# Pipelined transformer block: layer norms, windowed attention, low-rank squared-ReLU feed-forward

A Trainium2 kernel in raw Bass, and a series of changes to it. Each change is traced through the code, then its result is given.

`prepare` builds scaled and split weights, masks and identities, and `steps` then walks 32 steps of 256 rows, four steps to a sequence. One iteration has 32 slots; it runs the attention of step t, the norm and most projections of step t + 1, and the output projection and feed-forward of step t - 1. Each engine has its own instruction stream: PE does the matmuls and transposes, ACT the exponentials and copies, DVE the masked scores and evacuations, Pool the residuals and low halves, and SP the DMAs. Queries and keys pass from `qk32` through `qkp` into `Q3` and the two-step ring `K3` by DMA. Counting semaphores order the engines and the reuse of each buffer.

## The inputs

The reference program's inputs, by name, type and shape:

~~~text
L0_attn_x: float32 [8, 1024, 512]
L0_attn_Wq: float32 [512, 512]
L0_attn_bq: float32 [512]
L0_attn_Wk: float32 [512, 512]
L0_attn_bk: float32 [512]
L0_attn_Wv: float32 [512, 512]
L0_attn_bv: float32 [512]
L0_attn_Wo: float32 [512, 512]
L0_attn_bo: float32 [512]
L0_ffn_fast_b: float32 [16, 16]
L0_ffn_w_fc: float32 [2048, 512]
L0_ffn_w_proj: float32 [512, 2048]
L0_ffn_u: float32 [2048, 16]
L0_ffn_v: float32 [16, 512]
L0_ffn_gate: float32 []
~~~

## The kernel

This version passes the check below. Parts that the changes do not touch are left out, as marked.

~~~python
from contextlib import ExitStack
import concourse.bass as bass
from concourse import mybir
P = 128
BATCH, SEQ, D = 8, 1024, 512
HEADS, HD = 16, 32
HIDDEN, RANK = 2048, 16
WINDOW = 256
STEP = 256
TILES = STEP // P
PER_SEQ = SEQ // STEP
NSTEP = BATCH * PER_SEQ
KD = D // P
KH = HIDDEN // P
GROUP = P // HD
NGROUP = HEADS // GROUP
SLOTS = NGROUP * TILES * GROUP
NKC = WINDOW // P + 1
WIN = NKC * P
RING = 2 * STEP
ST = 3 * HD
LR = 6 * RANK
EPS = 1e-5
XS = 2.0 ** 11
NEG = -1e38
F32, F16, BF16, U32 = mybir.dt.float32, mybir.dt.float16, mybir.dt.bfloat16, mybir.dt.uint32
ALU, ACT, AX = mybir.AluOpType, mybir.ActivationFunctionType, mybir.AxisListType
RADD, RMAX = bass.bass_isa.ReduceOp.add, bass.bass_isa.ReduceOp.max
QK_SLOT = {1: 3, 12: 0, 16: 1, 25: 2}
XT_SLOT = {3: 0, 5: 1}
V_SLOT = {7: 0, 10: 1}
WO_SLOT = {6: 0, 8: 1}
X2_SLOT = {11: 0, 13: 1}
Z_SLOT = 15
FF1_SLOT = {17 + m: m for m in range(KH // 2)}
FF2_SLOT = {25 + n: n for n in range(2 * TILES)}
A_STATS, A_NORM = {0: 0, 2: 1}, {1: 0, 3: 1}
Y_NORM, B_STATS, B_NORM = {8: 0, 10: 1}, {9: 0, 11: 1}, {10: 0, 12: 1}
LAG_T, LAG_PV = 2, 3
LAG_RB, LAG_O, LAG_OT = 1, 4, 5
def need(eng, sem, value):
    if isinstance(value, int) and value <= 0:
        return
    eng.wait_ge(sem, value)
def settled_wait(eng, consts, sem, value):
    if not isinstance(value, int):
        value = eng.to_reg(value)
    eng.wait_ge(consts, 1)
    eng.wait_ge(sem, value)
class Iteration:
    def __init__(self, t, p, first=False, last=False, before=False, after=False,
                 last2=False):
        self.t, self.p = t, p
        self.has_next = not (last or after)
        self.has_now = not (before or after)
        self.has_prev = not (before or first)
        self.has_next2 = self.has_next and not last2
        self.before = before
def run_iterations(eng, body):
    body(Iteration(-1, PER_SEQ - 1, before=True))
    body(Iteration(0, 0, first=True))
# ... lines 62 to 68 left out
    body(Iteration(NSTEP, 0, after=True))
def lagged(it, slot, lag):
    j = slot - lag
    if j >= 0:
        return it.has_now, it.t, it.p, j
    return it.has_prev, it.t - 1, (it.p - 1) % PER_SEQ, j + SLOTS
def block_of(j):
    return j // (TILES * GROUP), j // GROUP % TILES, j % GROUP
def key_chunks(p, qc):
    c = p * TILES + qc
    return [(i, c - NKC + 1 + i) for i in range(NKC) if c - NKC + 1 + i >= 0]
def prepare(nc, A, W):
    with ExitStack() as ctx:
        def sb(name, shape, dt):
            return ctx.enter_context(nc.sbuf_tensor(name, shape, dt))
        def sem(name):
            return ctx.enter_context(nc.semaphore(name))
# ... lines 86 to 118 left out
        ps = [ctx.enter_context(nc.psum_tensor(f"pp{i}", [P, 512], F32)) for i in range(4)]
# ... lines 120 to 137 left out
        NPIECE = len(order)
        def piece(n):
            return stage[n % 3][:, :]
        @block.sync
        def _(sp):
            sp.dma_start(u_in[:], A["u"].rearrange("(m p) r -> p m r", p=P)).then_inc(s_small, 16)
            sp.dma_start(v_in[:], A["v"]).then_inc(s_small, 16)
            with nc.allow_non_contiguous_dma(reason="256 words"):
                sp.dma_start(fbT[:], A["fast_b"].rearrange("a r -> r a")).then_inc(s_small, 16)
                sp.dma_start(bqk[:, 0, :], A["bq"].rearrange("(c p) -> p c", p=P)).then_inc(s_small, 16)
                sp.dma_start(bqk[:, 1, :], A["bk"].rearrange("(c p) -> p c", p=P)).then_inc(s_small, 16)
            sp.dma_start(gate[:], A["gate"].rearrange("(a b) -> a b", a=1).to_broadcast([P, 1])).then_inc(s_small, 16)
            sp.dma_start(W["bv"][:], A["bv"].rearrange("(a d) -> a d", a=1).to_broadcast([P, D])).then_inc(s_small, 16)
            sp.dma_start(W["bo"][:], A["bo"].rearrange("(a d) -> a d", a=1).to_broadcast([P, D])).then_inc(s_small, 16)
            for n in range(NPIECE):
                if n >= 3:
                    m = n - 3
                    sp.wait_ge(*((s_stage_free, m + 1) if m < 4 else (s_hi_done, m - 3)))
                a = src[order[n]]
                d = piece(n).rearrange("p (c i) -> p c i", c=a.shape[1])
                sp.dma_start(d, a).then_inc(loaded[n % 3], 16)
        @block.gpsimd
        def _(g):
            g.memset(W["idf"][:], 0.0)
            g.memset(W["mask"][:], 0.0)
            g.memset(W["nhalf"][:], -0.5).then_inc(W["consts"], 1)
            g.memset(W["zsel"][:], -1.0)
            g.memset(pow_ex[:], 0.5).then_inc(s_pool, 1)
            g.wait_ge(s_pool, 1)
            g.affine_select(out=W["idf"][:], in_=W["idf"][:], compare_op=ALU.not_equal, fill=1.0, base=0,
                            pattern=[[-1, P]], channel_multiplier=1)
            m0, m2 = W["mask"][:, 0:P], W["mask"][:, WIN - P:WIN]
            g.affine_select(out=m0, in_=m0, compare_op=ALU.is_gt, fill=NEG, base=0,
                            pattern=[[1, P]], channel_multiplier=-1)
            g.affine_select(out=m2, in_=m2, compare_op=ALU.is_ge, fill=NEG, base=0,
                            pattern=[[-1, P]], channel_multiplier=1)
            for col, group in ((0, 3), (1, 5)):
                zs = W["zsel"][:, col:col + 1]
                last = g.affine_select(out=zs, in_=zs, compare_op=ALU.is_ge, fill=0.0, base=-group * RANK,
                                       pattern=[[0, 1]], channel_multiplier=1)
            last.then_inc(s_pool, 1)
            g.wait_ge(s_pool, 2)
            g.tensor_copy(W["idh"][:], W["idf"][:])
            g.tensor_copy(W["idb"][:], W["idf"][:]).then_inc(s_pool, 1)
            g.wait_ge(s_red, 1)
            g.partition_all_reduce(redA[:, 0:9], red[:, 0:9], P, RMAX).then_inc(s_red_all, 1)
            g.wait_ge(s_red, 2)
            g.partition_all_reduce(vss[:, 1:2], vss[:, 0:1], P, RADD).then_inc(s_red_all, 1)
            g.wait_ge(s_bounds, 1)
            g.tensor_tensor(pow_out[:], pow_in[:], pow_ex[:], ALU.pow).then_inc(s_red_all, 1)
# ... lines 188 to 237 left out
        def _(act):
            for w in range(4):
                act.wait_ge(s_scaled, w + 1)
                if w >= 2:
                    act.wait_ge(s_pt, len(jobs) - 16 + 4 * (w - 1))
                act.activation(s_hi[w % 2][:], piece(12 + w), ACT.Copy).then_inc(s_act_hi, 1)
        @block.vector
        def _(v):
            count = {}
            def then(ins, sem=dch):
                count[sem.name] = count.get(sem.name, 0) + 1
                ins.then_inc(sem, 1)
                v.wait_ge(sem, count[sem.name])
            def evacuate(n0, n1):
                for n in range(n0, n1):
                    job, b = jobs[n], ps[n % 4]
                    bh = b[:, :].bitcast(F16)
                    v.wait_ge(s_pt, n + 1)
                    if job == "vp":
                        ins = v.tensor_copy(vp[:].rearrange("p k c -> p (k c)"), b[:, 0:KD * LR])
                    elif job == "s2":
                        ins = v.tensor_copy(W["s2"][:], b[:, :])
                    elif job[0] == "t1":
                        m = 4 * job[1] + 2 * job[2]
                        ins = v.tensor_copy(W["t1"][:, :, m * P:(m + 2) * P],
                                            bh.rearrange("p (k c) -> p k c", k=KD))
                    elif job[0] == "t2":
                        _, c, h = job
                        ins = v.tensor_copy(W["t2"][:, 8 * h:8 * h + 8, c * P:(c + 1) * P],
                                            bh.rearrange("p (m c) -> p m c", m=8))
                    elif job[0] == "u":
                        h = job[1]
                        ins = v.tensor_copy(W["u"][:, 8 * h * P:(8 * h + 8) * P], b[0:LR, :].bitcast(BF16))
                    else:
                        _, w, c = job
                        ins = v.tensor_copy(
                            W["w"][:, w].rearrange("p a k o -> p (a k) o")[:, :, c * P:(c + 1) * P],
                            bh.rearrange("p (g c) -> p g c", g=2 * KD))
                    ins.then_inc(s_pe, 1)
# ... lines 277 to 335 left out
            v.tensor_tensor(c[:, 9:10], p2[:, 8:9], p2[:, 8:9], ALU.mult)
            v.tensor_scalar(c[:, 10:11], inv[:, 7:8], 2.0 ** 14, None, ALU.mult)
            v.tensor_scalar(c[:, 11:12], p2[:, 7:8], 2.0 ** -14, gate[:, 0:1], ALU.mult, ALU.mult)
            v.reciprocal(fac[:], s1[:])
            then(v.tensor_tensor(c[:, 4:5], p2[:, 6:7], p2[:, 3:4], ALU.mult))
            v.tensor_scalar(c[:, 0:3], c[:, 0:3], 1.0 / XS, None, ALU.mult)
            v.tensor_scalar(c[:, 3:4], c[:, 3:4], -(float(HD) ** -0.5) * 2.0 ** -28, None, ALU.mult)
            v.tensor_scalar(c[:, 4:5], c[:, 4:5], 2.0 ** -28, None, ALU.mult)
            v.tensor_scalar(W["bqs"][:, 0, :], bqk[:, 0, :], c[:, 5:6], None, ALU.mult)
            v.tensor_scalar(W["bqs"][:, 1, :], bqk[:, 1, :], c[:, 6:7], None, ALU.mult)
            v.tensor_scalar(W["bv"][:], W["bv"][:], c[:, 7:8], None, ALU.mult)
            v.tensor_scalar(W["c1"][:], s1[:], c[:, 8:9], None, ALU.mult)
            v.tensor_scalar(fac[:], fac[:], c[:, 11:12], None, ALU.mult)
            then(v.tensor_scalar(vp[:], vp[:], c[:, 10:11], None, ALU.mult))
            evacuate(13, 17)
            v.tensor_scalar(s2c[:], s2[:], c[:, 9:10], 2.0 ** -12, ALU.mult, ALU.mult).then_inc(s_red, 1)
            then(v.tensor_copy(W["v"][:, 0], vp[:]))
            v.tensor_tensor(W["v"][:, 1], vp[:], W["v"][:, 0], ALU.subtract)
            then(v.tensor_tensor(u_sc[:], u_in[:],
                                 fac[:].rearrange("p (m o) -> p m o", o=1).to_broadcast([P, KH, RANK]), ALU.mult))
            then(v.tensor_copy(u_part[:, 0], u_sc[:]))
            then(v.tensor_tensor(u_r[:], u_sc[:], u_part[:, 0], ALU.subtract))
            then(v.tensor_copy(u_part[:, 1], u_r[:]))
            then(v.tensor_tensor(u_part[:, 2], u_r[:], u_part[:, 1], ALU.subtract))
            for g, part in enumerate((0, 1, 2, 0, 1, 0)):
                last = v.tensor_copy(u_stack[:, :, g * RANK:(g + 1) * RANK], u_part[:, part])
            last.then_inc(s_red, 1)
            evacuate(17, 20)
            for w in range(4):
# ... lines 365 to 369 left out
                v.wait_ge(s_act_hi, w + 1)
                v.tensor_tensor(s_lo[w % 2][:], piece(n), s_hi[w % 2][:], ALU.subtract).then_inc(s_hi_done, 1)
            evacuate(28, 36)
def steps(nc, A, W, out):
    with ExitStack() as ctx:
        def sb(name, shape, dt):
            return ctx.enter_context(nc.sbuf_tensor(name, shape, dt))
        def bank(name):
            return ctx.enter_context(nc.psum_tensor(name, [P, 512], F32))
        def sem(name):
            return ctx.enter_context(nc.semaphore(name))
        xa = sb("xa", [P, TILES, D], F32)
        xn = sb("xn", [P, D], F32)
        xh, xl = sb("xh", [P, D], F16), sb("xl", [P, D], F16)
        xT = sb("xT", [P, 2, KD, STEP], F16)
        qk32 = sb("qk32", [P, 2, STEP], F32)
        qkp = sb("qkp", [P, 2, 2, STEP], F16)
        Q3 = sb("Q3", [ST, HEADS, STEP], F16)
        K3 = sb("K3", [ST, HEADS, RING], F16)
        V = sb("V", [P, SEQ // P, D], F32)
        NSM, NPT = 4, 8
        Sm = sb("Sm", [P, NSM, WIN], F32)
        nmax = sb("nmax", [P, 8], F32)
        sums = sb("sums", [P, 2, TILES, GROUP], F32)
        PTs = sb("PTs", [P, NPT, WIN], F32)
        rb = sb("rb", [P, TILES, GROUP, HD], F32)
        Rs = sb("Rs", [P, STEP], F32)
        o32 = sb("o32", [P, STEP], F32)
        OT = sb("OT", [P, 2, NGROUP, STEP], F16)
        xr = sb("xr", [P, TILES, D], F32)
        yb = sb("yb", [P, D], F32)
        x1 = sb("x1", [P, TILES, D], F32)
# ... lines 402 to 406 left out
        r32, sq32 = sb("r32", [P, 2 * STEP], F32), sb("sq32", [P, 2 * STEP], F32)
        r2 = sb("r2", [P, 2, KH, STEP], F16)
        yc = sb("yc", [P, TILES, D], F32)
        lnst = sb("lnst", [P, 4, 6], F32)
        lnmv = sb("lnmv", [P, 4, 2], F32)
        lnve = sb("lnve", [P, 4, 1], F32)
        lnrs = sb("lnrs", [P, 4, 2], F32)
        Sb = [bank("S0"), bank("S1")]
        PTb, Ob = bank("PTb"), bank("Ob")
        Fb = [bank("F0"), bank("F1")]
        Ab, Cb = bank("Ab"), bank("Cb")
        names = """xa_in0 xa_in1 a_st a_mv a_ve a_rs a_xn a_xh a_xl
            A_full A_free  qk_hi_done qk_lo_done stacked0 stacked1 stacked2 stacked3
            S_full S_done S_exp T_full PT_copied_act PT_copied_dve PT_used rb_done O_full Rs_done o32_done
            OT_hi OT_lo
            xr_in0 xr_in1 y_done y_st y_mv y_ve y_rs y_n x1_done b_st b_mv b_ve b_rs b_xn b_xh b_xl
            C_full C_free z_hi z_r1 z_mid z_done F_full0 F_full1 F_free0 F_free1 relu_done r2_hi r2_sq r2_lo
            c_y c_st c_mv c_ve c_rs c_n c_out stored0 stored1""".split()
        M = {n: sem(n) for n in names}
        def copied(eng, t, j):
            need(eng, M["PT_copied_dve" if j % 2 else "PT_copied_act"], t * (SLOTS // 2) + j // 2 + 1)
        NA = 8
        NC = 5
        NF = 5
        def xrow(ap, t, i):
            if isinstance(t, int):
                r0 = t * STEP + i * P
                return ap[r0:r0 + P, :]
            return ap[bass.ds(t * STEP + i * P, P), :]
        block = ctx.enter_context(nc.Block())
        @block.sync
        def _(sp):
            def load_x(t, i):
                need(sp, M["a_xn"], (t - 1) * TILES + i + 1)
                sp.dma_start(xa[:, i, :], xrow(A["x"], t, i)).then_inc(M[f"xa_in{i}"], 16)
            def stack(t, p, hg):
                slot = (p * TILES % (RING // P)) * P
                sp.wait_ge(M["qk_hi_done"], t * NGROUP + hg + 1)
                sp.wait_ge(M["qk_lo_done"], t * NGROUP + hg + 1)
                for r in range(GROUP):
                    h, rows = hg * GROUP + r, slice(r * HD, (r + 1) * HD)
                    for term, (qpart, kpart) in enumerate(((0, 0), (0, 1), (1, 0))):
                        dst = slice(term * HD, (term + 1) * HD)
                        sp.dma_start(Q3[dst, h, :], qkp[rows, qpart, 0, :]).then_inc(M[f"stacked{hg}"], 16)
                        sp.dma_start(K3[dst, h, slot:slot + STEP],
                                     qkp[rows, kpart, 1, :]).then_inc(M[f"stacked{hg}"], 16)
            def body(it):
                if it.before:
                    for i in range(TILES):
                        load_x(0, i)
                for s in range(SLOTS):
                    if s - 2 in QK_SLOT:
                        hg = QK_SLOT[s - 2]
                        if hg == 3 and it.has_now:
                            stack(it.t, it.p, hg)
                        if hg != 3 and it.has_next:
                            stack(it.t + 1, (it.p + 1) % PER_SEQ, hg)
                    if s == 4 and it.has_prev:
                        for i in range(TILES):
                            need(sp, M["x1_done"], (it.t - 2) * TILES + i + 1)
                            sp.dma_start(xr[:, i, :], xrow(A["x"], it.t - 1, i)).then_inc(M[f"xr_in{i}"], 16)
                    if s == 5 and it.has_next2:
                        for i in range(TILES):
                            load_x(it.t + 2, i)
                if it.has_prev:
                    for i in range(TILES):
                        sp.wait_ge(M["c_out"], (it.t - 1) * TILES + i + 1)
                        sp.dma_start(xrow(out, it.t - 1, i), yc[:, i, :]).then_inc(M[f"stored{i}"], 16)
            run_iterations(sp, body)
            for i in range(TILES):
                sp.wait_ge(M[f"stored{i}"], 16 * NSTEP)
        @block.tensor
        def _(pe):
            def scores(t, p, j):
                hg, qc, r = block_of(j)
                h = hg * GROUP + r
                if qc == 0 and r == 0:
                    pe.wait_ge(M[f"stacked{hg}"], (t + 1) * 6 * GROUP * 16)
                need(pe, M["S_done"], t * SLOTS + j - 1)
                kc = key_chunks(p, qc)
                runs = []
                for place, c in kc:
                    if runs and (c % (RING // P)) == runs[-1][1] + runs[-1][2]:
                        runs[-1][2] += 1
                    else:
                        runs.append([place, c % (RING // P), 1])
                for place, slot, n in runs:
                    mm = pe.matmul(Sb[j % 2][:, place * P:(place + n) * P], Q3[:, h, qc * P:(qc + 1) * P],
                                   K3[:, h, slot * P:(slot + n) * P], start=True, stop=True,
                                   skip_group_check=True)
                mm.then_inc(M["S_full"], 1)
            def transposes(t, p, j):
                hg, qc, r = block_of(j)
                pe.wait_ge(M["S_exp"], t * SLOTS + j + 1)
                copied(pe, t, j - 1)
                for place, _ in key_chunks(p, qc):
# ... lines 503 to 505 left out
            def weighted_values(t, p, g):
# ... lines 507 to 509 left out
                if qc == 0:
                    need(pe, M["o32_done"], t * NGROUP + hg)
                pe.wait_ge(M["A_free"], t * NA + 2 + qc + 1)
                kc = key_chunks(p, qc)
                for n, (place, c) in enumerate(kc):
# ... lines 515 to 521 left out
            def reciprocal_rows(t, hg):
                pe.wait_ge(M["rb_done"], t * NGROUP + hg + 1)
                for qc in range(TILES):
                    mm = pe.transpose(Ob[:, STEP + qc * P:STEP + (qc + 1) * P],
# ... lines 526 to 535 left out
            def a_transposes(t, i):
# ... lines 537 to 540 left out
                for part, x in enumerate((xh, xl)):
                    for k in range(KD):
                        mm = pe.transpose(bh[:, (part * KD + k) * P:(part * KD + k + 1) * P],
                                          x[:, k * P:(k + 1) * P], W["idh"][:])
                mm.then_inc(M["A_full"], 1)
            def values(t, i):
                need(pe, M["A_free"], t * NA + 2 + i)
                mm = product3(Ab[:, :], lambda a, k: xT[:, a, k, i * P:(i + 1) * P],
                              lambda a, k: W["w"][:, 2, a, k, :])
                mm.then_inc(M["A_full"], 1)
            def queries_keys(t, hg):
                need(pe, M["A_free"], t * NA + 4 + hg)
                for w in range(2):
                    mm = product3(Ab[:, w * STEP:(w + 1) * STEP],
                                  lambda a, k: W["w"][:, w, a, k, hg * P:(hg + 1) * P],
                                  lambda a, k: xT[:, a, k, :])
                mm.then_inc(M["A_full"], 1)
            def out_projection(t, i):
                need(pe, M["C_free"], t * (NC - 1) + i)
                need(pe, M["z_r1"], t) if i == 0 else None
                pe.wait_ge(M["OT_hi"], (t + 1) * NGROUP)
                pe.wait_ge(M["OT_lo"], (t + 1) * NGROUP)
                mm = product3(Cb[:, :], lambda a, k: OT[:, a, k, i * P:(i + 1) * P],
                              lambda a, k: W["w"][:, 3, a, k, :])
# ... lines 565 to 575 left out
            def low_rank(t):
                need(pe, M["C_free"], (t + 1) * (NC - 1))
                mm = product3(Cb[0:LR, 0:STEP], lambda a, k: W["v"][:, a, k, :], lambda a, k: x2T[:, a, k, :])
                mm.then_inc(M["C_full"], 1)
# ... lines 580 to 594 left out
            def ff_out(t, n):
# ... lines 596 to 598 left out
                if i == 0:
                    pe.wait_ge(M["r2_lo"], t * (KH // 2) + (q + 1) * KH // 4)
                    pe.wait_ge(M["r2_hi"], t * (KH // 2) + (q + 1) * KH // 4)
                for m in range(q * KH // 2, (q + 1) * KH // 2):
                    for part in range(2):
# ... lines 604 to 608 left out
            def body(it):
                nxt, now, prev = it.has_next, it.has_now, it.has_prev
                for s in range(SLOTS):
                    if now:
                        scores(it.t, it.p, s)
                    ok, t, p, j = lagged(it, s, LAG_T)
                    if ok:
                        transposes(t, p, j)
                    ok, t, p, j = lagged(it, s, LAG_PV)
                    if ok and j % GROUP == GROUP - 1:
                        weighted_values(t, p, j // GROUP)
                        if j // GROUP % TILES == TILES - 1:
                            reciprocal_rows(t, j // GROUP // TILES)
                    if s in XT_SLOT and nxt:
                        a_transposes(it.t + 1, XT_SLOT[s])
                    if s in V_SLOT and nxt:
                        values(it.t + 1, V_SLOT[s])
                    if s in QK_SLOT and (now if QK_SLOT[s] == 3 else nxt):
                        queries_keys(it.t if QK_SLOT[s] == 3 else it.t + 1, QK_SLOT[s])
                    if prev:
                        if s in WO_SLOT:
                            out_projection(it.t - 1, WO_SLOT[s])
                        if s in X2_SLOT:
                            c_transposes(it.t - 1, X2_SLOT[s])
                        if s == Z_SLOT:
                            low_rank(it.t - 1)
                        if s in FF1_SLOT:
                            hidden(it.t - 1, FF1_SLOT[s])
                        if s in FF2_SLOT:
                            ff_out(it.t - 1, FF2_SLOT[s])
            run_iterations(pe, body)
        @block.scalar
        def _(act):
            def exponentials(t, p, j):
                hg, qc, r = block_of(j)
                c0 = key_chunks(p, qc)[0][0] * P
                act.wait_ge(M["S_done"], t * SLOTS + j + 1)
                blk = Sm[:, j % NSM, c0:WIN]
                act.activation(blk, blk, ACT.Exp, bias=nmax[:, j % 8:j % 8 + 1], scale=-1.0,
                               accum_out=sums[:, hg % 2, qc, r:r + 1]).then_inc(M["S_exp"], 1)
            def copy_transposed(t, p, j):
                c0 = key_chunks(p, block_of(j)[1])[0][0] * P
                act.wait_ge(M["T_full"], t * SLOTS + j + 1)
                need(act, M["PT_used"], t * (SLOTS // GROUP) + (j - NPT) // GROUP + 1)
                act.activation(PTs[:, j % NPT, c0:WIN], PTb[:, c0:WIN], ACT.Copy).then_inc(M["PT_copied_act"], 1)
            def sum_rows(t, hg):
                act.wait_ge(M["O_full"], t * NGROUP + hg + 1)
                need(act, M["o32_done"], t * NGROUP + hg)
                act.activation(Rs[:], Ob[:, STEP:2 * STEP], ACT.Copy).then_inc(M["Rs_done"], 1)
            def out_hi(t, hg):
                act.wait_ge(M["o32_done"], t * NGROUP + hg + 1)
                need(act, M["C_full"], (t - 1) * NC + 2)
                act.activation(OT[:, 0, hg, :], o32[:], ACT.Copy).then_inc(M["OT_hi"], 1)
            def a_hi(t, i):
                act.wait_ge(M["a_xn"], t * TILES + i + 1)
                need(act, M["A_full"], t * NA + i if i else (t - 1) * NA + TILES)
                act.activation(xh[:], xn[:], ACT.Copy).then_inc(M["a_xh"], 1)
            def qk_bias(t, hg):
                act.wait_ge(M["A_full"], t * NA + 4 + hg + 1)
                need(act, M["qk_hi_done"], t * NGROUP + hg)
                need(act, M["qk_lo_done"], t * NGROUP + hg)
                act.activation(qk32[:, 0, :], Ab[:, 0:STEP], ACT.Identity, bias=W["bqs"][:, 0, hg:hg + 1],
                               scale=W["c"][:, 0:1])
                act.activation(qk32[:, 1, :], Ab[:, STEP:2 * STEP], ACT.Identity,
                               bias=W["bqs"][:, 1, hg:hg + 1], scale=W["c"][:, 1:2]).then_inc(M["A_free"], 1)
            def b_hi(t, i):
                act.wait_ge(M["b_xn"], t * TILES + i + 1)
                need(act, M["C_full"], t * NC + 2 + i if i else (t - 1) * NC + 2 + TILES)
                act.activation(x2h[:], x2n[:], ACT.Copy).then_inc(M["b_xh"], 1)
            def z_first(t):
                act.wait_ge(M["C_full"], t * NC + 5)
                act.activation(z_h[:], Cb[0:LR, 0:STEP], ACT.Copy).then_inc(M["z_hi"], 1)
            def z_second(t):
                act.wait_ge(M["z_r1"], t + 1)
                act.activation(z_m[:], z_r[:], ACT.Copy).then_inc(M["z_mid"], 1)
            def relu_square(t, m):
                b = m % 2
                act.wait_ge(M[f"F_full{b}"], t * NF + m // 2 + 1)
                need(act, M["r2_sq"], t * (KH // 2) + m)
                need(act, M["r2_hi"], t * (KH // 2) + m)
                for half in range(2):
                    ins = act.activation(r32[:, half * STEP:(half + 1) * STEP],
                                         Fb[b][:, half * STEP:(half + 1) * STEP], ACT.Relu,
                                         scale=W["c1"][:, 2 * m + half:2 * m + half + 1])
                ins.then_inc(M[f"F_free{b}"], 1)
                act.wait_ge(M[f"F_free{b}"], t * NF + m // 2 + 1)
                need(act, M["F_full1"], t * NF)
                act.activation(r2[:, 0, 2 * m:2 * m + 2, :].rearrange("p m n -> p (m n)"), r32[:],
                               ACT.Square).then_inc(M["r2_hi"], 1)
            def body(it):
                for s in range(SLOTS):
                    if it.has_now:
                        exponentials(it.t, it.p, s)
                    ok, t, p, j = lagged(it, s, LAG_T)
                    if ok and j % 2 == 0:
                        copy_transposed(t, p, j)
                    ok, t, p, j = lagged(it, s, LAG_O)
                    if ok and j % (TILES * GROUP) == TILES * GROUP - 1:
                        sum_rows(t, block_of(j)[0])
                    ok, t, p, j = lagged(it, s, LAG_OT)
                    if ok and j % (TILES * GROUP) == TILES * GROUP - 1:
                        out_hi(t, block_of(j)[0])
                    if s in A_NORM and it.has_next:
                        a_hi(it.t + 1, A_NORM[s])
                    if s - 1 in QK_SLOT:
                        hg = QK_SLOT[s - 1]
                        if it.has_now if hg == 3 else it.has_next:
                            qk_bias(it.t if hg == 3 else it.t + 1, hg)
                    if it.has_prev:
                        if s in B_NORM:
                            b_hi(it.t - 1, B_NORM[s])
                        if s == Z_SLOT:
                            z_first(it.t - 1)
                        if s == Z_SLOT + 1:
                            z_second(it.t - 1)
                        if s - 1 in FF1_SLOT:
                            relu_square(it.t - 1, FF1_SLOT[s - 1])
            run_iterations(act, body)
        @block.vector
        def _(v):
            def masked_scores(t, p, j):
                hg, qc, r = block_of(j)
                c0 = key_chunks(p, qc)[0][0] * P
                need(v, M["T_full"], t * SLOTS + j - NSM + 1)
                settled_wait(v, W["consts"], M["S_full"], t * SLOTS + j + 1)
                v.tensor_tensor_reduce(Sm[:, j % NSM, c0:WIN], Sb[j % 2][:, c0:WIN], W["mask"][:, c0:WIN],
                                       W["c"][:, 3:4], 3e38, ALU.add, ALU.min,
                                       nmax[:, j % 8:j % 8 + 1]).then_inc(M["S_done"], 1)
            def copy_transposed(t, p, j):
                c0 = key_chunks(p, block_of(j)[1])[0][0] * P
                v.wait_ge(M["T_full"], t * SLOTS + j + 1)
                need(v, M["PT_used"], t * (SLOTS // GROUP) + (j - NPT) // GROUP + 1)
                v.tensor_copy(PTs[:, j % NPT, c0:WIN], PTb[:, c0:WIN]).then_inc(M["PT_copied_dve"], 1)
            def reciprocals(t, hg):
                v.wait_ge(M["S_exp"], t * SLOTS + (hg + 1) * TILES * GROUP)
                need(v, M["O_full"], t * NGROUP + hg)
                v.reciprocal(rb[:].rearrange("p a r d -> p (a r) d"),
                             sums[:, hg % 2].rearrange("p a (r o) -> p (a r) o", o=1)
                             .to_broadcast([P, TILES * GROUP, HD])).then_inc(M["rb_done"], 1)
            def normalised(t, hg):
                v.wait_ge(M["Rs_done"], t * NGROUP + hg + 1)
                need(v, M["OT_hi"], t * NGROUP + hg)
                need(v, M["OT_lo"], t * NGROUP + hg)
                v.tensor_tensor(o32[:], Ob[:, 0:STEP], Rs[:], ALU.mult).then_inc(M["o32_done"], 1)
            def ln_stats(k, row, x, n):
                v.bn_stats(lnst[:, row, :], x).then_inc(M[k + "_st"], 1)
                settled_wait(v, W["consts"], M[k + "_st"], n + 1)
                v.bn_aggr(lnmv[:, row, :], lnst[:, row, :]).then_inc(M[k + "_mv"], 1)
                v.wait_ge(M[k + "_mv"], n + 1)
            def a_stats(t, i):
                n = t * TILES + i
                v.wait_ge(M[f"xa_in{i}"], (t + 1) * 16)
                ln_stats("a", 0, xa[:, i, :], n)
                v.tensor_scalar(lnve[:, 0, :], lnmv[:, 0, 1:2], EPS, XS ** -2, ALU.add,
                                ALU.mult).then_inc(M["a_ve"], 1)
            def a_norm(t, i):
# ... lines 765 to 770 left out
            def a_evacuate(t, i):
                v.wait_ge(M["A_full"], t * NA + i + 1)
                v.tensor_copy(xT[:].rearrange("p a k n -> p (a k) n")[:, :, i * P:(i + 1) * P],
                              Ab[:, :].bitcast(F16).rearrange("p (g n) -> p g n", g=2 * KD)
                              ).then_inc(M["A_free"], 1)
            def v_evacuate(t, p, i):
                v.wait_ge(M["A_full"], t * NA + 2 + i + 1)
                need(v, M["PT_used"], (t - 2) * (SLOTS // GROUP))
                v.scalar_tensor_tensor(V[:, p * TILES + i, :], Ab[:, :], W["c"][:, 2:3], W["bv"][:],
                                       ALU.mult, ALU.add).then_inc(M["A_free"], 1)
            def qk_hi(t, hg):
                v.wait_ge(M["A_free"], t * NA + 4 + hg + 1)
                b, c = (hg - 1, t + 1) if hg else (NGROUP - 1, t)
                need(v, M[f"stacked{b}"], c * 6 * GROUP * 16)
                v.tensor_copy(qkp[:, 0], qk32[:]).then_inc(M["qk_hi_done"], 1)
            def y_evacuate(t, i):
                n = t * TILES + i
                v.wait_ge(M["C_full"], t * NC + i + 1)
                need(v, M["x1_done"], n)
                v.scalar_tensor_tensor(yb[:], Cb[:, :], W["c"][:, 4:5], W["bo"][:], ALU.mult,
                                       ALU.add).then_inc(M["C_free"], 1)
                v.wait_ge(M["C_free"], t * (NC - 1) + i + 1)
                ln_stats("y", 1, yb[:], n)
                v.tensor_scalar(lnve[:, 1, :], lnmv[:, 1, 1:2], EPS, None, ALU.add).then_inc(M["y_ve"], 1)
            def y_norm(t, i):
                n = t * TILES + i
                v.wait_ge(M["y_rs"], n + 1)
                v.tensor_scalar(yb[:], yb[:], lnmv[:, 1, 0:1], lnrs[:, 1, 0:1], ALU.subtract,
                                ALU.mult).then_inc(M["y_n"], 1)
            def b_stats(t, i):
                n = t * TILES + i
                v.wait_ge(M["x1_done"], n + 1)
                ln_stats("b", 2, x1[:, i, :], n)
                v.tensor_scalar(lnve[:, 2, :], lnmv[:, 2, 1:2], EPS, XS ** -2, ALU.add,
                                ALU.mult).then_inc(M["b_ve"], 1)
# ... lines 806 to 818 left out
            def z_rest(t):
                v.wait_ge(M["z_hi"], t + 1)
                need(v, M["z_done"], t)
                v.scalar_tensor_tensor(z_r[:], z_h[:], W["zsel"][0:LR, 0:1], Cb[0:LR, 0:STEP], ALU.mult,
                                       ALU.add).then_inc(M["z_r1"], 1)
            def z_last(t):
                v.wait_ge(M["z_mid"], t + 1)
                need(v, M["F_full1"], t * NF)
                v.scalar_tensor_tensor(z6[:], z_m[:], W["zsel"][0:LR, 1:2], z_r[:], ALU.mult,
                                       ALU.add).then_inc(M["z_done"], 1)
            def square_lo(t, m):
                v.wait_ge(M["r2_sq"], t * (KH // 2) + m + 1)
                v.wait_ge(M["r2_hi"], t * (KH // 2) + m + 1)
                v.tensor_tensor(r2[:, 1, 2 * m:2 * m + 2, :].rearrange("p m n -> p (m n)"), sq32[:],
                                r2[:, 0, 2 * m:2 * m + 2, :].rearrange("p m n -> p (m n)"),
                                ALU.subtract).then_inc(M["r2_lo"], 1)
            def c_evacuate(t, i):
                n = t * TILES + i
# ... lines 837 to 840 left out
                ln_stats("c", 3, yc[:, i, :], n)
                v.tensor_scalar(lnve[:, 3, :], lnmv[:, 3, 1:2], EPS, None, ALU.add).then_inc(M["c_ve"], 1)
            def c_norm(t, i):
                n = t * TILES + i
# ... lines 845 to 898 left out
        def _(g):
            def rstd(k, row, n):
                g.wait_ge(M[k + "_ve"], n + 1)
                g.tensor_tensor(lnrs[:, row, 0:1], lnve[:, row, :], W["nhalf"][:], ALU.pow).then_inc(M[k + "_rs"], 1)
            def a_lo(t, i):
                n = t * TILES + i
                g.wait_ge(M["a_xh"], n + 1)
                need(g, M["A_full"], t * NA + i if i else (t - 1) * NA + TILES)
                g.tensor_tensor(xl[:], xn[:], xh[:], ALU.subtract).then_inc(M["a_xl"], 1)
            def qk_lo(t, hg):
                g.wait_ge(M["qk_hi_done"], t * NGROUP + hg + 1)
                need(g, M["S_full"], (t - 1) * SLOTS + (hg + 1) * TILES * GROUP)
                g.tensor_tensor(qkp[:, 1], qk32[:], qkp[:, 0], ALU.subtract).then_inc(M["qk_lo_done"], 1)
            def out_lo(t, hg):
                g.wait_ge(M["OT_hi"], t * NGROUP + hg + 1)
                g.tensor_tensor(OT[:, 1, hg, :], o32[:], OT[:, 0, hg, :], ALU.subtract).then_inc(M["OT_lo"], 1)
            def first_residual(t, i):
                n = t * TILES + i
                g.wait_ge(M["y_n"], n + 1)
                g.wait_ge(M[f"xr_in{i}"], (t + 1) * 16)
                need(g, M["c_out"], (t - 1) * TILES + i + 1)
                g.tensor_tensor(x1[:, i, :], yb[:], xr[:, i, :], ALU.add).then_inc(M["x1_done"], 1)
            def b_lo(t, i):
                n = t * TILES + i
                g.wait_ge(M["b_xh"], n + 1)
                need(g, M["C_full"], t * NC + 2 + i if i else (t - 1) * NC + 2 + TILES)
                g.tensor_tensor(x2l[:], x2n[:], x2h[:], ALU.subtract).then_inc(M["b_xl"], 1)
            def square(t, m):
                g.wait_ge(M[f"F_free{m % 2}"], t * NF + m // 2 + 1)
                need(g, M["r2_lo"], t * (KH // 2) + m)
                g.tensor_tensor(sq32[:], r32[:], r32[:], ALU.mult).then_inc(M["r2_sq"], 1)
            def second_residual(t, i):
                n = t * TILES + i
                g.wait_ge(M["c_n"], n + 1)
                g.tensor_tensor(yc[:, i, :], yc[:, i, :], x1[:, i, :], ALU.add).then_inc(M["c_out"], 1)
            def body(it):
                for s in range(SLOTS):
                    ok, t, p, j = lagged(it, s, LAG_OT)
                    if ok and j % (TILES * GROUP) == TILES * GROUP - 1:
                        out_lo(t, block_of(j)[0])
                    if it.has_next:
                        t = it.t + 1
                        if s in A_STATS:
                            rstd("a", 0, t * TILES + A_STATS[s])
                        if s in A_NORM:
                            a_lo(t, A_NORM[s])
                    if s - 2 in QK_SLOT:
                        hg = QK_SLOT[s - 2]
                        if it.has_now if hg == 3 else it.has_next:
                            qk_lo(it.t if hg == 3 else it.t + 1, hg)
                    if it.has_prev:
                        t = it.t - 1
                        if s - 1 in WO_SLOT:
                            rstd("y", 1, t * TILES + WO_SLOT[s - 1])
                        if s in Y_NORM:
                            first_residual(t, Y_NORM[s])
                        if s in B_STATS:
                            rstd("b", 2, t * TILES + B_STATS[s])
                        if s in B_NORM:
                            b_lo(t, B_NORM[s])
                        if s - 1 in FF1_SLOT:
                            square(t, FF1_SLOT[s - 1])
                        if s - 1 in FF2_SLOT and FF2_SLOT[s - 1] % 2:
                            rstd("c", 3, t * TILES + FF2_SLOT[s - 1] // 2)
                        if s - 2 in FF2_SLOT and FF2_SLOT[s - 2] % 2:
                            second_residual(t, FF2_SLOT[s - 2] // 2)
            run_iterations(g, body)
def build(nc, A, out):
    with ExitStack() as ctx:
        def sb(name, shape, dt):
            return ctx.enter_context(nc.sbuf_tensor(name, shape, dt))
        W = {
            "w": sb("w_attn", [P, 4, 2, KD, D], F16),
            "t1": sb("t1", [P, KD, HIDDEN], F16),
            "t2": sb("t2", [P, KH, D], F16),
            "u": sb("u_T", [LR, HIDDEN], BF16),
            "v": sb("v_T", [P, 2, KD, LR], F16),
            "bo": sb("bo_rows", [P, D], F32), "bv": sb("bv_rows", [P, D], F32),
            "s2": sb("s2_rows", [P, D], F32),
            "mask": sb("mask", [P, WIN], F32),
            "idf": sb("idf", [P, P], F32), "idh": sb("idh", [P, P], F16), "idb": sb("idb", [P, P], BF16),
            "nhalf": sb("nhalf", [P, 1], F32), "zsel": sb("zsel", [P, 2], F32),
            "c": sb("scales", [P, 12], F32), "c1": sb("c1", [P, KH], F32),
            "bqs": sb("bqs", [P, 2, KD], F32),
            "consts": ctx.enter_context(nc.semaphore("consts_ready")),
        }
        prepare(nc, A, W)
        steps(nc, A, W, out)
def kernel(**inputs):
    import numpy as np
    import concourse.bacc as bacc
    from concourse.bass_utils import run_bass_kernel_spmd
    nc = bacc.Bacc("TRN2", target_bir_lowering=False, num_devices=1)
    arrays, A = {}, {}
    for name, a in inputs.items():
# ... lines 994 to 1000 left out
        A[short] = nc.dram_tensor(f"in_{short}", a.shape, mybir.dt.from_np(a.dtype), kind="ExternalInput").ap()
    out = nc.dram_tensor("out_0", (BATCH * SEQ, D), F32, kind="ExternalOutput").ap()
# ... lines 1003 to 1006 left out
~~~

## The check

Each version is built for the chip and then run in the instruction-level simulator with its race detector on. The run must end, and the outputs must be finite and agree with the reference within bounds. A version can fail by a data race (a PSUM bank conflict among them), a semaphore race, a deadlock, NaN or inf, wrong values, a read of memory that it has not written, or a refusal by the build. The simulator fills memory that was never written with NaN and refuses most reads of bytes that still belong to an earlier tile.

## Change 1, to the kernel above

~~~diff
--- before.py
+++ after.py
@@ -685,7 +685,6 @@
                 b = m % 2
                 act.wait_ge(M[f"F_full{b}"], t * NF + m // 2 + 1)
                 need(act, M["r2_sq"], t * (KH // 2) + m)
-                need(act, M["r2_hi"], t * (KH // 2) + m)
                 for half in range(2):
                     ins = act.activation(r32[:, half * STEP:(half + 1) * STEP],
                                          Fb[b][:, half * STEP:(half + 1) * STEP], ACT.Relu,
@@ -729,8 +728,8 @@
             def masked_scores(t, p, j):
                 hg, qc, r = block_of(j)
                 c0 = key_chunks(p, qc)[0][0] * P
+                v.wait_ge(M["S_full"], t * SLOTS + j + 1)
                 need(v, M["T_full"], t * SLOTS + j - NSM + 1)
-                settled_wait(v, W["consts"], M["S_full"], t * SLOTS + j + 1)
                 v.tensor_tensor_reduce(Sm[:, j % NSM, c0:WIN], Sb[j % 2][:, c0:WIN], W["mask"][:, c0:WIN],
                                        W["c"][:, 3:4], 3e38, ALU.add, ALU.min,
                                        nmax[:, j % 8:j % 8 + 1]).then_inc(M["S_done"], 1)
~~~

The change removes the `r2_hi` wait before the `Relu` calls in `relu_square`, and in `masked_scores` it puts a plain `S_full` wait ahead of the `T_full` wait in place of `settled_wait`. Two things are to be checked: whether each `Square` has finished reading `r32` before the next `Relu` writes it, and whether the waits in `masked_scores` cover every buffer its instruction reads and writes.

In `relu_square(t, m)` two `Relu` calls write `r32`, and a `Square` then reads it and raises `r2_hi`. Pool's `square(t, m)` also reads `r32` and raises `r2_sq`; both readers start from the same `F_free` count. Besides the `F_full` wait for the new bank, `relu_square` now has before its `Relu` calls only `need(act, M["r2_sq"], t * (KH // 2) + m)`. At t = 0, m = 1 it asks for 1, and `square(0, 0)` gives that without any `Square`, since its `r2_lo` threshold is 0. For larger m the count leads through `r2_lo` to the `Square` of m - 2, never that of m - 1. That one precedes the `Relu` in issue order only, so no count says that it has finished reading `r32`.

In `masked_scores`, `S_full` covers `Sb[j % 2]`. `T_full` at t * 32 + j - 3 covers block j - 4, the last reader of `Sm[j % NSM]`; its transposes waited for `S_exp`, so block j - 8 has read its `nmax` column. Both waits precede the instruction, so their order is immaterial. The dropped `consts` wait counted only the `nhalf` memset, which comes before the `affine_select` calls on `mask`, so it was not what made `mask` complete for this instruction. This place holds; the version has a data race on `r32`.

Verdict: it fails with a data race.

Result: the version failed with a data race.

~~~text
RaceCondition: Single-core race (core 0)
WRITE(r32) without proper synchronization with prior op READ(r32) which is Activation instruction #123, but this WRITE is only synchronized with Activation instructions through #122.
Prior Instruction I-9133 : ACT Activation wait:S[F_free0]>=1 out=[dt.float16@r2_set:[[8192, 128], [1, 512]]] in=[dt.float32@r32_set:[[512, 128], [1, 512]], 0, 1, 0] func=ActivationFunctionType.Square  update:S[r2_hi]++1
Current Instruction I-9141 : ACT Activation wait:S[r2_sq]>=1 out=[dt.float32@r32_set:[[512, 128], [1, 256]]] in=[dt.float32@F1_set:[[512, 128], [1, 256]], 0, dt.float32@c1_set+2:[[16, 128], [1, 1]], 0] func=ActivationFunctionType.Relu 
~~~

## Change 2, to the kernel above

~~~diff
--- before.py
+++ after.py
@@ -383,9 +383,9 @@
         xh, xl = sb("xh", [P, D], F16), sb("xl", [P, D], F16)
         xT = sb("xT", [P, 2, KD, STEP], F16)
         qk32 = sb("qk32", [P, 2, STEP], F32)
-        qkp = sb("qkp", [P, 2, 2, STEP], F16)
-        Q3 = sb("Q3", [ST, HEADS, STEP], F16)
-        K3 = sb("K3", [ST, HEADS, RING], F16)
+        qkp = sb("qkp", [P, 2, 2, 2, STEP], F16)
+        QK3 = sb("QK3", [ST, HEADS, 1 + RING // STEP, STEP], F16)
+        Q3, K3 = QK3[:, :, 0, :], QK3[:, :, 1:, :].rearrange("p h b n -> p h (b n)")
         V = sb("V", [P, SEQ // P, D], F32)
         NSM, NPT = 4, 8
         Sm = sb("Sm", [P, NSM, WIN], F32)
@@ -440,31 +440,30 @@
                 need(sp, M["a_xn"], (t - 1) * TILES + i + 1)
                 sp.dma_start(xa[:, i, :], xrow(A["x"], t, i)).then_inc(M[f"xa_in{i}"], 16)
             def stack(t, p, hg):
-                slot = (p * TILES % (RING // P)) * P
+                ring = 1 + p % (RING // STEP)
                 sp.wait_ge(M["qk_hi_done"], t * NGROUP + hg + 1)
                 sp.wait_ge(M["qk_lo_done"], t * NGROUP + hg + 1)
                 for r in range(GROUP):
-                    h, rows = hg * GROUP + r, slice(r * HD, (r + 1) * HD)
+                    parts = qkp[r * HD:(r + 1) * HD, hg % 2].rearrange("p w a n -> p (w a) n")
                     for term, (qpart, kpart) in enumerate(((0, 0), (0, 1), (1, 0))):
-                        dst = slice(term * HD, (term + 1) * HD)
-                        sp.dma_start(Q3[dst, h, :], qkp[rows, qpart, 0, :]).then_inc(M[f"stacked{hg}"], 16)
-                        sp.dma_start(K3[dst, h, slot:slot + STEP],
-                                     qkp[rows, kpart, 1, :]).then_inc(M[f"stacked{hg}"], 16)
+                        kplace = 2 + kpart
+                        sp.dma_start(QK3[term * HD:(term + 1) * HD, hg * GROUP + r, 0:ring + 1:ring],
+                                     parts[:, qpart:kplace + 1:kplace - qpart]).then_inc(M[f"stacked{hg}"], 16)
             def body(it):
                 if it.before:
                     for i in range(TILES):
                         load_x(0, i)
                 for s in range(SLOTS):
+                    if s == 0 and it.has_prev:
+                        for i in range(TILES):
+                            need(sp, M["x1_done"], (it.t - 2) * TILES + i + 1)
+                            sp.dma_start(xr[:, i, :], xrow(A["x"], it.t - 1, i)).then_inc(M[f"xr_in{i}"], 16)
                     if s - 2 in QK_SLOT:
                         hg = QK_SLOT[s - 2]
                         if hg == 3 and it.has_now:
                             stack(it.t, it.p, hg)
                         if hg != 3 and it.has_next:
                             stack(it.t + 1, (it.p + 1) % PER_SEQ, hg)
-                    if s == 4 and it.has_prev:
-                        for i in range(TILES):
-                            need(sp, M["x1_done"], (it.t - 2) * TILES + i + 1)
-                            sp.dma_start(xr[:, i, :], xrow(A["x"], it.t - 1, i)).then_inc(M[f"xr_in{i}"], 16)
                     if s == 5 and it.has_next2:
                         for i in range(TILES):
                             load_x(it.t + 2, i)
@@ -481,7 +480,7 @@
                 hg, qc, r = block_of(j)
                 h = hg * GROUP + r
                 if qc == 0 and r == 0:
-                    pe.wait_ge(M[f"stacked{hg}"], (t + 1) * 6 * GROUP * 16)
+                    pe.wait_ge(M[f"stacked{hg}"], (t + 1) * 3 * GROUP * 16)
                 need(pe, M["S_done"], t * SLOTS + j - 1)
                 kc = key_chunks(p, qc)
                 runs = []
@@ -780,9 +779,9 @@
                                        ALU.mult, ALU.add).then_inc(M["A_free"], 1)
             def qk_hi(t, hg):
                 v.wait_ge(M["A_free"], t * NA + 4 + hg + 1)
-                b, c = (hg - 1, t + 1) if hg else (NGROUP - 1, t)
-                need(v, M[f"stacked{b}"], c * 6 * GROUP * 16)
-                v.tensor_copy(qkp[:, 0], qk32[:]).then_inc(M["qk_hi_done"], 1)
+                b, c = (hg - 2, t + 1) if hg >= 2 else (hg - 2 + NGROUP, t)
+                need(v, M[f"stacked{b}"], c * 3 * GROUP * 16)
+                v.tensor_copy(qkp[:, hg % 2, :, 0], qk32[:]).then_inc(M["qk_hi_done"], 1)
             def y_evacuate(t, i):
                 n = t * TILES + i
                 v.wait_ge(M["C_full"], t * NC + i + 1)
@@ -908,7 +907,8 @@
             def qk_lo(t, hg):
                 g.wait_ge(M["qk_hi_done"], t * NGROUP + hg + 1)
                 need(g, M["S_full"], (t - 1) * SLOTS + (hg + 1) * TILES * GROUP)
-                g.tensor_tensor(qkp[:, 1], qk32[:], qkp[:, 0], ALU.subtract).then_inc(M["qk_lo_done"], 1)
+                g.tensor_tensor(qkp[:, hg % 2, :, 1], qk32[:], qkp[:, hg % 2, :, 0],
+                                ALU.subtract).then_inc(M["qk_lo_done"], 1)
             def out_lo(t, hg):
                 g.wait_ge(M["OT_hi"], t * NGROUP + hg + 1)
                 g.tensor_tensor(OT[:, 1, hg, :], o32[:], OT[:, 0, hg, :], ALU.subtract).then_inc(M["OT_lo"], 1)
~~~

The change merges `Q3` and `K3` into `QK3` with one DMA per term, double-buffers `qkp`, adjusts the `stacked` counts, and loads `xr` at slot 0. Two things are to be checked: whether the strided slices in `stack` pair each `qkp` part with its place in `QK3`, and whether `qk_hi` and `qk_lo` write a `qkp` half only after its earlier DMAs have read it.

`parts` numbers query high 0, query low 1, key high 2 and key low 3. The three slices are 0:3:2, 0:4:3 and 1:3:1, which pick (0, 2), (0, 3) and (1, 2): the terms high-high, high-low and low-high. The destination `0:ring + 1:ring` picks 0 and `ring`, with `ring` = 1 + p % 2. Index 0 is `Q3`; index 1 + p % 2 is column (p % 2) * 256 of `K3`, the former `slot`. Each part meets its place, and 12 DMAs add the 192 per step that `scores` awaits.

Half `hg % 2` was last used by group hg - 2 of step t, or hg + 2 of step t - 1. `qk_hi` waits for exactly that group, at 192 * (t + 1) or 192 * t, so all its DMAs have read the half. `qk_lo` follows `qk_hi_done` of the same group and inherits this.

The `xr` load at slot 0 waits for `x1_done` of step `it.t - 2`, whose add belongs to the previous iteration, so its rows are free and SP waits on no later DMA.

Verdict: it passes the check.

Result: the version passed the check.

## Change 3, on top of change 2

~~~diff
--- before.py
+++ after.py
@@ -480,7 +480,7 @@
                 hg, qc, r = block_of(j)
                 h = hg * GROUP + r
                 if qc == 0 and r == 0:
-                    pe.wait_ge(M[f"stacked{hg}"], (t + 1) * 3 * GROUP * 16)
+                    pe.wait_ge(M[f"stacked{hg}"], (t + 1) * 6 * GROUP * 16)
                 need(pe, M["S_done"], t * SLOTS + j - 1)
                 kc = key_chunks(p, qc)
                 runs = []
~~~

The change raises the `stacked` threshold in `scores` from three to six increments of 16 per head and step, leaving `stack` and `qk_hi` as they are. Two things are to be checked: whether the DMAs that `stack` can issue before `scores` proceeds bring `stacked` to the awaited value, and whether the threshold in `qk_hi` matches the DMAs that read the `qkp` half it overwrites.

`stack` issues one DMA per term: 3 terms, 4 heads, 16 each, so 192 per group and step. `scores` for t = 0, group 0 now waits for `stacked0` at 384. The iteration marked `before` issues `stack` for step 0, groups 0 to 2, which brings `stacked0` to 192. The other 192 must come from step 1's `stack`, which SP reaches at slot 14 of iteration 0.

At slot 3 of that iteration SP first meets `stack` for step 0, group 3, which needs `qk_hi_done` at 4. `qk_hi(0, 3)` needs `A_free` at 8, from `qk_bias(0, 3)`, which needs `A_full` from `queries_keys(0, 3)`. PE issues that product at slot 1, behind the `scores` of slot 0 where it is waiting. PE waits for SP and SP for PE.

The threshold in `qk_hi` is still 192 per step for the group that last used the same half, equal to the 12 DMAs that read it, so that place holds. No engine can advance `stacked0`, and the kernel deadlocks in its first attention slot.

Verdict: it deadlocks.

Result: the version deadlocked.

~~~text
DeadlockException: Deadlock detected!
simulate(): machine quiescent with 48 timeline(s) still parked — deadlock:
  core 0 I-10912: parked on SemWait { wait: SyncWait { sync_type: semaphore, id: 133, ant_name: Some("S_full"), wait_mode: sem_ge_imm, wait_value: Some(1), wait_reg: None }, receive_overhead_ns: 7 }
  core 0 I-10914: parked on DeviceAcquire { device: Engine { engine: DVE, component: WAIT_STAGE }, role: OTHER, parts: DeviceParts { mask: 65535, mode: 0 } }
  core 0 I-10916: parked on DeviceAcquire { device: Engine { engine: DVE, component: WAIT_STAGE }, role: OTHER, parts: DeviceParts { mask: 65535, mode: 0 } }
  core 0 I-14300: parked on SemWait { wait: SyncWait { sync_type: semaphore, id: 120, ant_name: Some("a_ve"), wait_mode: sem_ge_imm, wait_value: Some(3), wait_reg: None }, receive_overhead_ns: 35 }
[cut]
~~~

## Change 4, to the kernel above

~~~diff
--- before.py
+++ after.py
@@ -41,11 +41,6 @@
 def need(eng, sem, value):
     if isinstance(value, int) and value <= 0:
         return
-    eng.wait_ge(sem, value)
-def settled_wait(eng, consts, sem, value):
-    if not isinstance(value, int):
-        value = eng.to_reg(value)
-    eng.wait_ge(consts, 1)
     eng.wait_ge(sem, value)
 class Iteration:
     def __init__(self, t, p, first=False, last=False, before=False, after=False,
@@ -160,7 +155,7 @@
         def _(g):
             g.memset(W["idf"][:], 0.0)
             g.memset(W["mask"][:], 0.0)
-            g.memset(W["nhalf"][:], -0.5).then_inc(W["consts"], 1)
+            g.memset(W["nhalf"][:], -0.5)
             g.memset(W["zsel"][:], -1.0)
             g.memset(pow_ex[:], 0.5).then_inc(s_pool, 1)
             g.wait_ge(s_pool, 1)
@@ -416,7 +411,7 @@
         Fb = [bank("F0"), bank("F1")]
         Ab, Cb = bank("Ab"), bank("Cb")
         names = """xa_in0 xa_in1 a_st a_mv a_ve a_rs a_xn a_xh a_xl
-            A_full A_free  qk_hi_done qk_lo_done stacked0 stacked1 stacked2 stacked3
+            A_full A_free V_done qk32_done qk_hi_done qk_lo_done stacked0 stacked1 stacked2 stacked3
             S_full S_done S_exp T_full PT_copied_act PT_copied_dve PT_used rb_done O_full Rs_done o32_done
             OT_hi OT_lo
             xr_in0 xr_in1 y_done y_st y_mv y_ve y_rs y_n x1_done b_st b_mv b_ve b_rs b_xn b_xh b_xl
@@ -443,6 +438,7 @@
                 slot = (p * TILES % (RING // P)) * P
                 sp.wait_ge(M["qk_hi_done"], t * NGROUP + hg + 1)
                 sp.wait_ge(M["qk_lo_done"], t * NGROUP + hg + 1)
+                need(sp, M["S_full"], (t - 1) * SLOTS + (hg + 1) * TILES * GROUP)
                 for r in range(GROUP):
                     h, rows = hg * GROUP + r, slice(r * HD, (r + 1) * HD)
                     for term, (qpart, kpart) in enumerate(((0, 0), (0, 1), (1, 0))):
@@ -729,8 +725,8 @@
             def masked_scores(t, p, j):
                 hg, qc, r = block_of(j)
                 c0 = key_chunks(p, qc)[0][0] * P
+                v.wait_ge(M["S_full"], t * SLOTS + j + 1)
                 need(v, M["T_full"], t * SLOTS + j - NSM + 1)
-                settled_wait(v, W["consts"], M["S_full"], t * SLOTS + j + 1)
                 v.tensor_tensor_reduce(Sm[:, j % NSM, c0:WIN], Sb[j % 2][:, c0:WIN], W["mask"][:, c0:WIN],
                                        W["c"][:, 3:4], 3e38, ALU.add, ALU.min,
                                        nmax[:, j % 8:j % 8 + 1]).then_inc(M["S_done"], 1)
@@ -752,7 +748,7 @@
                 v.tensor_tensor(o32[:], Ob[:, 0:STEP], Rs[:], ALU.mult).then_inc(M["o32_done"], 1)
             def ln_stats(k, row, x, n):
                 v.bn_stats(lnst[:, row, :], x).then_inc(M[k + "_st"], 1)
-                settled_wait(v, W["consts"], M[k + "_st"], n + 1)
+                v.wait_ge(M[k + "_st"], n + 1)
                 v.bn_aggr(lnmv[:, row, :], lnst[:, row, :]).then_inc(M[k + "_mv"], 1)
                 v.wait_ge(M[k + "_mv"], n + 1)
             def a_stats(t, i):
@@ -907,7 +903,6 @@
                 g.tensor_tensor(xl[:], xn[:], xh[:], ALU.subtract).then_inc(M["a_xl"], 1)
             def qk_lo(t, hg):
                 g.wait_ge(M["qk_hi_done"], t * NGROUP + hg + 1)
-                need(g, M["S_full"], (t - 1) * SLOTS + (hg + 1) * TILES * GROUP)
                 g.tensor_tensor(qkp[:, 1], qk32[:], qkp[:, 0], ALU.subtract).then_inc(M["qk_lo_done"], 1)
             def out_lo(t, hg):
                 g.wait_ge(M["OT_hi"], t * NGROUP + hg + 1)
@@ -980,7 +975,6 @@
             "nhalf": sb("nhalf", [P, 1], F32), "zsel": sb("zsel", [P, 2], F32),
             "c": sb("scales", [P, 12], F32), "c1": sb("c1", [P, KH], F32),
             "bqs": sb("bqs", [P, 2, KD], F32),
-            "consts": ctx.enter_context(nc.semaphore("consts_ready")),
         }
         prepare(nc, A, W)
         steps(nc, A, W, out)
~~~

The change replaces `settled_wait` by plain waits, removes `consts`, moves the `S_full` wait from `qk_lo` to `stack`, and declares two semaphores. Two things are to be checked: whether `stack` writes `Q3` and `K3` only after the previous step's `scores` have read them, without blocking a DMA that those need, and whether `mask` and `nhalf` are complete before their readers without `consts`.

`stack` writes `Q3` and a `K3` block last read by the previous step's `scores` at the latest: step p writes ring chunks 2p and 2p + 1 over 2p - 4 and 2p - 3. It now waits for `S_full` at (t - 1) * 32 + (hg + 1) * 8, all eight blocks of its group, and matmuls complete in program order. At t = 0 the value is at most 0 and `need` returns. Formerly SP waited for `qk_lo_done` behind the same count, so SP is held by nothing new; those blocks need `stacked{hg}` of step t - 1, issued earlier on SP. `qk_lo` still follows `qk_hi`, which waited for the DMAs that read `qkp`.

`consts` counted only the `nhalf` memset, ahead of the `affine_select` calls on `mask`. Those calls precede `last`, and Pool passes `g.wait_ge(s_pool, 2)` after it. `S_full` descends through `stacked` and `qk_lo_done` from a later Pool instruction, so DVE reads a finished `mask`. `nhalf` precedes the `pow_ex` memset, and `g.wait_ge(s_pool, 1)` completes both before Pool's own `rstd` reads it. Both places hold.

Verdict: it passes the check.

Result: the version passed the check.

## Change 5, on top of change 4

~~~diff
--- before.py
+++ after.py
@@ -341,7 +341,7 @@
             v.tensor_scalar(W["bv"][:], W["bv"][:], c[:, 7:8], None, ALU.mult)
             v.tensor_scalar(W["c1"][:], s1[:], c[:, 8:9], None, ALU.mult)
             v.tensor_scalar(fac[:], fac[:], c[:, 11:12], None, ALU.mult)
-            then(v.tensor_scalar(vp[:], vp[:], c[:, 10:11], None, ALU.mult))
+            v.tensor_scalar(vp[:], vp[:], c[:, 10:11], None, ALU.mult)
             evacuate(13, 17)
             v.tensor_scalar(s2c[:], s2[:], c[:, 9:10], 2.0 ** -12, ALU.mult, ALU.mult).then_inc(s_red, 1)
             then(v.tensor_copy(W["v"][:, 0], vp[:]))
@@ -411,7 +411,7 @@
         Fb = [bank("F0"), bank("F1")]
         Ab, Cb = bank("Ab"), bank("Cb")
         names = """xa_in0 xa_in1 a_st a_mv a_ve a_rs a_xn a_xh a_xl
-            A_full A_free V_done qk32_done qk_hi_done qk_lo_done stacked0 stacked1 stacked2 stacked3
+            A_full A_free  qk_hi_done qk_lo_done stacked0 stacked1 stacked2 stacked3
             S_full S_done S_exp T_full PT_copied_act PT_copied_dve PT_used rb_done O_full Rs_done o32_done
             OT_hi OT_lo
             xr_in0 xr_in1 y_done y_st y_mv y_ve y_rs y_n x1_done b_st b_mv b_ve b_rs b_xn b_xh b_xl
~~~

The change issues the scaling of `vp` without the `then` increment and wait, and drops the names `V_done` and `qk32_done`. Two things are to be checked: whether the scaled `vp` is complete before the `tensor_copy` into `W["v"][:, 0]` reads it, and whether the scaled `fac` is complete before the `tensor_tensor` that writes `u_sc` reads it.

The scaling of `vp` writes it in place on DVE, now with no increment. The `tensor_copy` into `W["v"][:, 0]` reads it after `evacuate(13, 17)` and the `s2c` instruction. The waits passed between are `v.wait_ge(s_pt, n + 1)` for n = 13 to 16, each asking that a job's bank be filled. With `ps[n % 4]` those banks were last emptied for jobs 9 to 12, before the scaling. `s2c` raises `s_red`, which DVE does not wait for here. So no semaphore orders the read of `vp` after its write.

The scaling of `fac` stands one instruction earlier, and its reader is the `tensor_tensor` into `u_sc`. Before that reader, `then(v.tensor_copy(W["v"][:, 0], vp[:]))` waits for a later instruction of the same FIFO engine, so `fac` is complete.

By the page "VectorE: DVE Perf Modes" of the Trainium skill, one intervening instruction removed the stale read it measured, and five stand here. It is the check's rule that is broken: an unsynchronised read after write on `vp`, a data race.

Verdict: it fails with a data race.

Result: the version failed with a data race.

~~~text
RaceCondition: Single-core race (core 0)
READ(vp) without proper synchronization with prior op WRITE(vp) which is DVE instruction #128, but this READ is only synchronized with DVE instructions through #119.
Prior Instruction I-693 : DVE TensorScalarPtr out=[dt.float32@vp_set:[[384, 128], [1, 384]]] in=[dt.float32@vp_set:[[384, 128], [1, 384]], dt.float32@scales_set+10:[[12, 128], [1, 1]]] op0=AluOpType.mult reverse0=False op1=AluOpType.bypass reverse1=False apply_transpose=False is_tensor_scalar_addr=False is_scalar_tensor_tensor=False is_tensor_tensor_scan=False negate_second_output=False 
Current Instruction I-703 : DVE TensorCopy out=[dt.float16@v_T_set:[[768, 128], [1, 384]]] in=[dt.float32@vp_set:[[384, 128], [1, 384]]]  update:S[dve_step]++1
~~~
